# A change to a kernel

A Trainium2 kernel in raw Bass. Each change is traced through the code before it is run; then its result is given, and at the end why.

## The inputs

From the reference program:

~~~python
kernel_name = 'mk_flamingo_gated_d1_seqx_r4_92af99'
~~~

The reference program's inputs, by name, type and shape:

~~~text
x: float32 [4, 512, 512]
ctx_2048: float32 [4, 512, 512]
g_xattn: float32 [1]
g_ffn: float32 [1]
L0_xattn_Wq: float32 [512, 512]
L0_xattn_bq: float32 [512]
L0_xattn_Wk: float32 [512, 512]
L0_xattn_bk: float32 [512]
L0_xattn_Wv: float32 [512, 512]
L0_xattn_bv: float32 [512]
L0_xattn_Wo: float32 [512, 512]
L0_xattn_bo: float32 [512]
L0_ffn_weight: float32 [512, 512]
L0_ffn_scale_weight: float32 [512]
L0_ffn_bias: float32 [512]
~~~

## The kernel

This version passes the check below. Parts that the changes do not touch are left out, as marked.

~~~python
from contextlib import ExitStack
import concourse.bass as bass
from concourse import mybir
F32 = mybir.dt.float32
F32R = mybir.dt.float32r
ALU = mybir.AluOpType
ACT = mybir.ActivationFunctionType
AXIS_X = mybir.AxisListType.X
P = 128
B, S, D = 4, 512, 512
H, HD = 16, 32
KC = D // P
QH = P // HD
TILES = 2
TOK = TILES * P
CHUNKS = B * S // TOK
PER_B = S // TOK
OCT = 8
OCTS = P // OCT
PAIRS = OCT // 2
HT = H * TILES
BANK = 512
GROUPS = QH
# ... lines 24 to 35 stand in the diff
def gated_attention_kernel(nc, x, ctx_t, g_attn, g_ffn, wq_t, bq, wk_t, bk, wv_t, bv, wo_t, bo,
                           wf_t, scale, bf, v_scratch, out):
    stack = ExitStack()
    with stack:
        def sb(name, shape, dt=F32):
            return stack.enter_context(nc.sbuf_tensor(name, shape, dt))
        def psum(name, banks=1):
            return stack.enter_context(nc.psum_tensor(name, [P, banks * BANK], F32))
        def sem(name):
            return stack.enter_context(nc.semaphore(name))
        weights = {n: sb(f"{n}_parts", [P, 2, KC, D], F32R) for n in ("wv", "wq", "wk", "wo", "wf")}
        ident = sb("ident", [P, P])
        same_token = sb("same_token", [P, OCT])
        bq_col, bk_col = sb("bq_col", [P, KC]), sb("bk_col", [P, KC])
        bv_row, bo_row, bf_row = sb("bv_row", [P, D]), sb("bo_row", [P, D]), sb("bf_row", [P, D])
        scale_row = sb("scale_row", [P, D])
        gates = sb("gates", [P, 2])
        tanh_g = sb("tanh_g", [P, 2])
        minus_half = sb("minus_half", [P, TILES])
        x_norm = sb("x_norm", [P, TILES, D])
        x_res = sb("x_res", [P, TILES, D])
        stats = [sb(f"stats{i}", [P, TILES, 6]) for i in (1, 2)]
        moments = [sb(f"moments{i}", [P, TILES, 2]) for i in (1, 2)]
        var_eps = [sb(f"var_eps{i}", [P, TILES]) for i in (1, 2)]
        rstd = [sb(f"rstd{i}", [P, TILES]) for i in (1, 2)]
        ctx_raw = sb("ctx_raw", [P, KC, TOK])
        ctx_parts = sb("ctx_parts", [P, 2, KC, TOK], F32R)
        xa_parts = sb("xa_parts", [P, 2, KC, TOK], F32R)
        x2_parts = sb("x2_parts", [P, 2, KC, TOK], F32R)
        q_t, k_t = sb("q_t", [P, GROUPS, KC, GT]), sb("k_t", [P, GROUPS, KC, GT])
        v_or_norm = sb("v_or_norm", [P, TILES, D])
        v_rows = x2_norm = v_or_norm
        q_pad = sb("q_pad", [P, GROUPS, QH, KC, GT])
        k_rows = sb("k_rows", [P, QH, KC, GT])
        k_keys = sb("k_keys", [P, GT, H])
        v_keys = sb("v_keys", [P, TILES * OCTS, HD])
        turned = sb("turned", [P, OCTS, 2, 2, H])
        peak = sb("peak", [P, OCTS, 2])
        probs = sb("probs", [P, OCTS, 2, H])
        total = sb("total", [P, OCTS, 2])
        inv_total = sb("inv_total", [P, OCTS, 2])
# ... lines 77 to 82 stand in the diff
        w_raw = [w.rearrange("p (k n) -> p k n", k=KC) for w in (
            spread_flat[:, 0], spread_flat[:, 1], late[:].rearrange("p a n -> p (a n)"))]
        acc = [psum(f"acc{i}") for i in range(2)]
        turn_ps = [psum(f"turn_ps{i}") for i in range(2)]
        score_ps = [psum(f"score_ps{i}") for i in range(2)]
        attn_ps = psum("attn_ps", 2)
        last_tile = ((acc[1], slice(0, D // 2)), (attn_ps, slice(D // 2, D)))
        biases_in, bv_in, consts_in = sem("biases_in"), sem("bv_in"), sem("consts_in")
        x_in, res_in, ctx_in = sem("x_in"), sem("res_in"), sem("ctx_in")
        q_moved, k_moved, k_laid = sem("q_moved"), sem("k_moved"), sem("k_laid")
        q_saved = sem("q_saved")
# ... lines 94 to 99 stand in the diff
        ctx0_lo = sem("ctx0_lo")
        w_scaled, w_hi, w_lo = sem("w_scaled"), sem("w_hi"), sem("w_lo")
        v_mm, q_mm, k_mm, o_mm, f_mm = (sem(n) for n in ("v_mm", "q_mm", "k_mm", "o_mm", "f_mm"))
        score_mm, attn_mm, x1_turned, x2_turned = (
            sem(n) for n in ("score_mm", "attn_mm", "x1_turned", "x2_turned"))
        v_out, q_out, k_out, o_out, f_out, a_out = (
            sem(n) for n in ("v_out", "q_out", "k_out", "o_out", "f_out", "a_out"))
        x1_hi, x1_lo, x2_hi, x2_lo, ctx_hi, ctx_lo, at_hi, at_lo = (
# ... lines 108 to 114 stand in the diff
        n_rstd = [sem(f"n{i}_rstd") for i in (1, 2)]
        n_done = [sem(f"n{i}_done") for i in (1, 2)]
        res_biased, x2_biased = sem("res_biased"), sem("x2_biased")
        q_scratch = nc.dram_tensor("q_scratch", (P, KC * TOK), F32, kind="Internal").ap()
        k_scratch = nc.dram_tensor("k_scratch", (P, KC * TOK), F32, kind="Internal").ap()
        x_rows = x.rearrange("b s d -> (b s) d")
        out_rows = out.rearrange("b s d -> (b s) d")
        def tiles_of(rows, c):
            return rows[bass.ds(c * TOK, TOK), :].rearrange("(t p) n -> p t n", p=P)
        def by_rows(w):
            return w.rearrange("(k p) n -> p k n", p=P)
        W_ORDER = [("wk", wk_t, 0, (0, P, D // 2)), ("wq", wq_t, 1, (0, D // 2)), ("wv", wv_t, 2, (0, D // 2)),
                   ("wo", wo_t, 0, (0, D // 2)), ("wf", wf_t, 2, (0, D // 2))]
        WK, WQ, WV, WO, WF = range(len(W_ORDER))
# ... lines 129 to 134 stand in the diff
        block = stack.enter_context(nc.Block())
        def steps(engine, step, ahead=2):
            step(0)
            step(1)
            with engine.Fori(2, CHUNKS - ahead) as i:
                step(i)
            for i in range(CHUNKS - ahead, CHUNKS + 1):
                step(i)
        def exists(c):
            return not isinstance(c, int) or 0 <= c < CHUNKS
        def first(c):
# ... lines 146 to 155 stand in the diff
                reached(sp, x1_turned, TILES * c)
                sp.sem_inc(sp_passed, 1)
                sp.dma_start(x_norm[:], tiles_of(x_rows, c)).then_inc(x_in, DMA)
            def load_res(c):
                reached(sp, o_out, TILES * c)
                sp.sem_inc(sp_passed, 1)
                sp.dma_start(x_res[:], tiles_of(x_rows, c)).then_inc(res_in, DMA)
            def load_ctx(c):
                reached(sp, ctx_lo, c)
                if isinstance(c, int) and c == 1:
                    sp.wait_ge(ctx0_lo, 1)
                sp.sem_inc(sp_passed, 1)
                sp.dma_start(ctx_raw[:], ctx_t[:, bass.ds(c * TOK, TOK)].rearrange(
                    "(k p) n -> p k n", p=P)).then_inc(ctx_in, DMA)
            def save_q(c):
                sp.wait_ge(q_out, KC * (c + 1))
                reached(sp, q_moved, DMA * GROUPS * c)
# ... lines 173 to 182 left out
            def save_k(c):
                sp.wait_ge(k_out, KC * (c + 1))
                reached(sp, k_moved, DMA * GROUPS * c)
                sp.sem_inc(sp_passed, 1)
                sp.dma_start(k_scratch[:], k_t[:].rearrange("p t m n -> p (t m n)")).then_inc(k_saved, DMA)
            def load_k(c):
                sp.wait_ge(k_saved, DMA * (c + 1))
                sp.sem_inc(sp_passed, 1)
                reached(sp, k_laid, c)
                for t in range(GROUPS):
                    sp.dma_start(k_rows[HD * t:HD * (t + 1)].rearrange("p q m n -> p q (m n)"),
                                 k_scratch[:].rearrange("(q d) (t x) -> t d q x", q=QH, t=GROUPS)[t]
# ... lines 195 to 198 left out
                sp.dma_start(tiles_of(v_scratch, c), v_rows[:]).then_inc(v_saved, DMA)
            def load_v(c):
                sp.wait_ge(v_saved, DMA * (c + 1))
                reached(sp, attn_mm, 2 * c)
# ... lines 203 to 216 stand in the diff
                    if W_ORDER[m][2] == slot:
                        sp.wait_ge(w_lo, pieces_to(m, len(W_ORDER[m][3]) - 1))
                sp.dma_start(piece(w_raw[slot], n, j), piece(by_rows(w), n, j)).then_inc(w_in[n, j], DMA)
            load_ctx(0)
# ... lines 221 to 240 left out
            load_w(WF, 0)
            load_w(WF, 1)
            sp.dma_start(scale_row[:], scale.partition_broadcast(P)).then_inc(consts_in, DMA)
            for n_gate, dram in enumerate((g_attn, g_ffn)):
                sp.dma_start(gates[:, n_gate:n_gate + 1], dram.partition_broadcast(P)).then_inc(consts_in, DMA)
            for row, dram in ((bo_row, bo), (bf_row, bf)):
                sp.dma_start(row[:], dram.partition_broadcast(P)).then_inc(consts_in, DMA)
            load_v(0)
# ... lines 249 to 257 stand in the diff
                    save_k(i + 1)
                    load_k(i + 1)
                    save_q(i + 1)
                    load_q(i + 1)
                if exists(i + 1):
                    save_v(i + 1)
                if exists(i - 1) and not late_f(i - 1):
                    save_y(i - 1)
                if exists(i + 1):
                    load_v(i + 1)
                if exists(i + 3):
                    load_x(i + 3)
# ... lines 270 to 276 stand in the diff
                if user in ("v", "o", "f"):
                    pe.wait_ge({"v": v_out, "o": o_out, "f": f_out}[user], TILES * c + b + 1)
                elif user:
                    pe.wait_ge({"q": q_out, "k": k_out}[user], KC * c + 2 * (b + 1))
            def product(dst, left, right, low_ready=None):
                terms = [(k, a, b) for a, b in ((HI, HI), (HI, LO), (LO, HI)) for k in range(KC)]
                for n, (k, a, b) in enumerate(terms):
                    if low_ready and (k, a) == (0, LO):
# ... lines 285 to 295 stand in the diff
            def cols_layer(w, parts, done, prev, prev_c, w_new=None, between=None):
                for b in range(2):
                    bank_free(prev, prev_c, b)
                    for m in (2 * b, 2 * b + 1):
                        if between and m == 2:
                            between()
                        if w_new is not None and P * m in W_ORDER[w_new][3]:
                            pe.wait_ge(w_lo, pieces_to(w_new, W_ORDER[w_new][3].index(P * m)))
                        last = product(acc[b][:, TOK * (m % 2):TOK * (m % 2 + 1)],
                                       lambda a, k: weights[w][:, a, k, P * m:P * (m + 1)],
                                       lambda c, k: parts[:, c, k, :])
                    last.then_inc(done, 1)
            def turn(src, done, t):
                for k in range(KC):
                    last = pe.transpose(turn_ps[t][:, P * k:P * (k + 1)], src[:, t, P * k:P * (k + 1)], ident[:])
                last.then_inc(done, 1)
            def turn_x1(c, prev):
# ... lines 313 to 316 left out
            def turn_x2(c, prev, tiles=range(TILES)):
                for t in tiles:
                    pe.wait_ge(n_done[1], TILES * c + t + 1)
                    prev(t)
                    turn(x2_norm, x2_turned, t)
            def x1_read(c):
                return lambda t: pe.wait_ge(x1_lo, TILES * c + t + 1)
            def x2_read(c):
                return lambda t: pe.wait_ge(x2_lo, TILES * c + t + 1)
            def v_layer(c):
                rows_layer(ctx_parts, "wv", v_mm, lambda t: bank_free("q", c, t))
            def q_layer(c, w_new=None):
                pe.wait_ge(x1_lo, TILES * (c + 1))
                cols_layer("wq", xa_parts, q_mm, "k", c, w_new)
            def k_layer(c, prev, prev_c, w_new=None, between=None):
                pe.wait_ge(ctx_lo, c + 1)
                cols_layer("wk", ctx_parts, k_mm, prev, prev_c, w_new, between)
            def o_layer(c, prev, prev_c):
                def high_ready(t):
# ... lines 336 to 350 stand in the diff
                for b in range(2):
                    reached(pe, s_turned, 2 * c if isinstance(c, int) and c == 0 else 2 * c - 1 + b)
                    for o in range(ROUNDS_A_BANK):
                        for pair in range(PAIRS):
                            n = PAIRS * (ROUNDS_A_BANK * b + o) + pair
                            last = pe.matmul(
                                score_ps[b][HD * pair:HD * (pair + 1), P * o:P * (o + 1)],
                                k_keys[:, 2 * n:2 * n + 2].rearrange("p s g -> p (s g)"),
                                q_pad[:].rearrange("p t q m (n s) -> p (t q m) n s", s=2)[:, :, n],
                                start=True, stop=True)
                    last.then_inc(score_mm, 1)
            def attend(c):
# ... lines 363 to 369 stand in the diff
                            last = pe.matmul(
                                attn_ps[HD * t:HD * (t + 1), P * eight:P * (eight + 1)],
                                v_keys[:, GT // OCT * t + eight, :],
                                spread[:, GROUPS // TILES * eight + t // TILES, H * (t % TILES):H * (t % TILES + 1), :],
                                start=True, stop=True)
                    last.then_inc(attn_mm, 1)
            def keep_clock(count):
                for _ in range(count):
                    pe.matmul(score_ps[0][:, :P], ident[:], ident[:], start=True, stop=True)
            pe.wait_ge(consts_made, 1)
            keep_clock(WARM[0])
            pe.wait_ge(ctx0_lo, 1)
            k_layer(0, None, 0, w_new=WK, between=lambda: turn_x1(0, lambda t: None))
            q_layer(0, w_new=WQ)
            pe.wait_ge(w_lo, pieces_to(WV, 1))
            v_layer(0)
# ... lines 386 to 439 stand in the diff
                high(ctx_parts[:, HI], ctx_raw[:]).then_inc(ctx_hi, 1)
# ... lines 441 to 446 stand in the diff
                    if m % 2 == 0:
                        act.wait_ge(ready, 2 * c + m // 2 + 1)
                    nc.scalar.activation(
                        dst[:, :, m, :],
                        acc[m // 2][:, TOK * (m % 2):TOK * (m % 2 + 1)].rearrange("p (t n) -> p t n", t=GROUPS),
                        ACT.Identity, bias=bias[:, m:m + 1]).then_inc(done, 1)
# ... lines 453 to 456 left out
            def lay_keys(c):
                act.wait_ge(k_moved, DMA * GROUPS * (c + 1))
                reached(act, score_mm, 2 * c)
                nc.scalar.activation(k_keys[:].rearrange("p n (m q) -> p n m q", q=QH),
                                     k_rows[:].rearrange("p q m n -> p n m q"), ACT.Identity).then_inc(k_laid, 1)
            def attn_copy(c, tile):
                if tile == 0:
                    act.wait_ge(attn_mm, 2 * (c + 1))
# ... lines 465 to 481 stand in the diff
                name, _, slot, _ = W_ORDER[n]
                if n == WF:
                    act.wait_ge(w_scaled, j + 1)
# ... lines 485 to 496 left out
            w_high(WO, 0)
            w_high(WO, 1)
            ctx_high(1)
# ... lines 500 to 507 stand in the diff
                    k_bias(i + 1)
                if first(i):
                    act.wait_ge(consts_in, 5 * DMA)
                    nc.scalar.activation(tanh_g[:], gates[:], ACT.Tanh).then_inc(gates_done, 1)
                if exists(i + 1):
                    q_bias(i + 1)
                if first(i):
                    w_high(WF, 0)
                    w_high(WF, 1)
                if exists(i):
                    attn_copy(i, 0)
# ... lines 519 to 529 stand in the diff
            steps(act, scalar_step)
        @block.vector
        def _(dve):
            def low(dst, src, hi):
                return nc.vector.tensor_tensor(dst, src, hi.bitcast(F32), ALU.subtract)
            def turned_lo(parts, hi_done, done, c, tiles=range(TILES)):
                for t in tiles:
                    dve.wait_ge(hi_done, TILES * c + t + 1)
                    n = slice(P * t, P * (t + 1))
                    low(parts[:, LO, :, n], turn_ps[t][:].rearrange("p (k n) -> p k n", k=KC),
                        parts[:, HI, :, n]).then_inc(done, 1)
            def row_stats(which, src, c, t):
                if which == 0 and t == 0:
                    dve.wait_ge(x_in, DMA * (c + 1))
                if which == 1:
                    dve.wait_ge(o_out, TILES * c + t + 1)
                nc.vector.bn_stats(stats[which][:, t, :], src[:, t, :]).then_inc(n_stats[which], 1)
            def variance(which, c, tiles):
                done = TILES * c + tiles[-1] + 1
                dve.wait_ge(n_stats[which], done)
                dve.sem_inc(dve_passed, 1)
                for t in tiles:
                    nc.vector.bn_aggr(moments[which][:, t, :], stats[which][:, t, :]).then_inc(n_aggr[which], 1)
                dve.wait_ge(n_aggr[which], done)
                t = slice(tiles[0], tiles[-1] + 1)
                nc.vector.tensor_scalar(var_eps[which][:, t], moments[which][:, t, 1], EPS, None,
                                        ALU.add).then_inc(n_eps[which], len(tiles))
            def norm_stats(which, src, c, tiles=(0, 1)):
                for t in tiles:
                    row_stats(which, src, c, t)
                variance(which, c, tiles)
            def norm_apply(which, src, dst, c, tiles=(0, 1)):
                dve.wait_ge(n_rstd[which], TILES * c + tiles[-1] + 1)
                for t in tiles:
                    nc.vector.tensor_scalar(dst[:, t, :], src[:, t, :], moments[which][:, t, 0:1],
# ... lines 565 to 575 stand in the diff
                nc.vector.tensor_tensor(raw, raw, scale_row[:, D // 2 * j:D // 2 * (j + 1)].unsqueeze(1)
                                        .broadcast_to([P, KC, D // 2]), ALU.mult).then_inc(w_scaled, 1)
            def w_low(n, j):
                name, _, slot, _ = W_ORDER[n]
                dve.wait_ge(w_hi, pieces_to(n, j))
                low(piece(weights[name][:, LO], n, j), piece(w_raw[slot], n, j),
                    piece(weights[name][:, HI], n, j)).then_inc(w_lo, 1)
            def v_bias(c, t):
                dve.wait_ge(v_mm, TILES * c + t + 1)
                if exists(c - 2):
                    dve.wait_ge(x2_turned, TILES * (c - 1))
                else:
                    reached(dve, v_saved, DMA * c)
                nc.vector.tensor_tensor(v_rows[:, t, :], acc[t][:], bv_row[:], ALU.add).then_inc(v_out, 1)
            def scores_turn(c):
                flat = turned[:].rearrange("p o a b g -> p (o a b g)")
                for b in range(2):
                    dve.wait_ge(score_mm, 2 * c + b + 1)
                    nc.vector.transpose(
                        flat[:, BANK * b:BANK * (b + 1)].rearrange("p (e s x) -> p e s x", s=2, x=HT),
                        score_ps[b][:].rearrange("p (e x s) -> p e s x", x=HT, s=2)).then_inc(s_turned, 1)
            def own(token):
                return turned[:, :, token, token, :]
            def softmax_a(c):
                dve.wait_ge(s_turned, 2 * (c + 1))
                for s in range(2):
                    nc.vector.tensor_reduce(peak[:, :, s], own(s), AXIS_X, ALU.max).then_inc(s_peak, 1)
                for s in range(2):
                    dve.wait_ge(s_peak, 2 * c + s + 1)
                    last = nc.vector.tensor_tensor(probs[:, :, s, :], own(s),
                                                   peak[:, :, s].unsqueeze(2).broadcast_to([P, OCTS, H]),
                                                   ALU.subtract)
                last.then_inc(s_sub, 1)
            def softmax_b(c):
                dve.wait_ge(s_exp, c + 1)
                nc.vector.tensor_reduce(total[:], probs[:], AXIS_X, ALU.add).then_inc(s_total, 1)
# ... lines 612 to 614 left out
                nc.vector.tensor_tensor(probs[:], probs[:], inv_total[:].unsqueeze(3).broadcast_to([P, OCTS, 2, H]),
                                        ALU.mult).then_inc(s_probs, 1)
                dve.wait_ge(s_probs, c + 1)
                nc.vector.transpose(probs_t[:].rearrange("p o c -> p (o c)"),
                                    probs[:].rearrange("p o s g -> p (o s g)")).then_inc(s_back, 1)
# ... lines 620 to 626 stand in the diff
                    same_token[:].unsqueeze(1).broadcast_to([P, n * HT, OCT]), ALU.mult).then_inc(spread_dve, 1)
            def attn_low(c, t):
# ... lines 629 to 646 stand in the diff
            w_low(WK, 0)
            w_low(WK, 1)
            norm_stats(0, x_norm, 0)
            norm_apply(0, x_norm, x_norm, 0)
# ... lines 651 to 656 left out
            norm_stats(0, x_norm, 1)
            norm_apply(0, x_norm, x_norm, 1)
# ... lines 659 to 664 left out
            def vector_step(i):
# ... lines 666 to 683 left out
                if first(i):
# ... lines 685 to 688 left out
                    for row, n in ((bo_row, 0), (bf_row, 1)):
                        nc.vector.tensor_scalar(row[:], row[:], tanh_g[:, n:n + 1], None,
                                                ALU.mult).then_inc(rows_scaled, 1)
                if exists(i - 1):
                    for t in range(TILES):
                        second_stats(i - 1, t)
                        second_apply(i - 1, t)
                if exists(i + 2):
                    norm_stats(0, x_norm, i + 2)
                    if first(i):
                        w_low(WF, 0)
                        w_low(WF, 1)
                    norm_apply(0, x_norm, x_norm, i + 2)
                if exists(i - 1):
                    turned_lo(x2_parts, x2_hi, x2_lo, i - 1)
                v_bias(i + 1, 0)
                v_bias(i + 1, 1)
                if not late_f(i - 1):
                    attn_low(i, 0)
                    attn_low(i, 1)
                    if exists(i - 1):
                        f_residual(i - 1, 0)
                        f_residual(i - 1, 1)
            def last_softmax_step(i):
                attn_low(i - 1, 0)
# ... lines 714 to 740 stand in the diff
            steps(dve, vector_step)
        @block.gpsimd
        def _(pool):
            def root(which, c, first=0, count=TILES):
                t = slice(first, first + count)
                pool.wait_ge(n_eps[which], TILES * c + first + count)
                nc.gpsimd.tensor_tensor(rstd[which][:, t], var_eps[which][:, t], minus_half[:, t],
                                        ALU.pow).then_inc(n_rstd[which], count)
            def ctx_low(c, first_k=0):
                pool.wait_ge(ctx_hi, c + 1)
                k = slice(first_k, KC)
                nc.gpsimd.tensor_tensor(ctx_parts[:, LO, k], ctx_raw[:, k], ctx_parts[:, HI, k].bitcast(F32),
                                        ALU.subtract).then_inc(ctx_lo, 1)
            def res_bias(c):
                pool.wait_ge(res_in, DMA * (c + 1))
                for t in range(TILES):
                    nc.gpsimd.tensor_tensor(x_res[:, t, :], x_res[:, t, :], bo_row[:], ALU.add
                                            ).then_inc(res_biased, 1)
# ... lines 759 to 775 stand in the diff
            nc.gpsimd.memset(same_token[:], 1.0).then_inc(made, 1)
            nc.gpsimd.memset(minus_half[:], -0.5).then_inc(made, 1)
            pool.wait_ge(made, 3)
            nc.gpsimd.affine_select(out=ident[:], in_=ident[:], compare_op=ALU.not_equal, fill=1.0, base=0,
                                    pattern=[[-1, P]], channel_multiplier=1).then_inc(consts_made, 1)
            nc.gpsimd.affine_select(out=same_token[:], in_=same_token[:], compare_op=ALU.is_ge, fill=0.0, base=0,
                                    pattern=[[-H, OCT]], channel_multiplier=1).then_inc(made, 1)
            pool.wait_ge(made, 4)
            nc.gpsimd.affine_select(out=same_token[:], in_=same_token[:], compare_op=ALU.is_ge, fill=0.0,
                                    base=H - 1, pattern=[[H, OCT]], channel_multiplier=-1).then_inc(consts_made, 1)
            ctx_low(0, KC // 2)
            root(0, 0)
            nc.gpsimd.memset(q_pad[:], 0.0).then_inc(zeroed, 1)
            root(0, 1)
            ctx_low(1)
# ... lines 791 to 797 stand in the diff
                    root(1, i - 1, 1, 1)
                if exists(i + 2):
                    root(0, i + 2)
                if exists(i - 1):
                    x2_bias(i - 1)
                if exists(i):
                    if first(i):
# ... lines 805 to 809 left out
def kernel(**inputs):
# ... lines 811 to 815 left out
    def cols(v):
# ... lines 817 to 837 left out
~~~

## The check

Each version is built for the chip and then run in the instruction-level simulator with its race detector on. The run must end, and the outputs must be finite and agree with the reference within bounds. A version can fail by a data race, a semaphore race, a deadlock, NaN or inf, wrong values, a read of memory that it has not written, or a refusal by the build. The simulator fills memory that was never written with NaN and refuses most reads of bytes that still belong to an earlier tile.

## Change 1, to the kernel above

~~~diff
--- before.py
+++ after.py
@@ -24,12 +24,12 @@
 GT = TOK // GROUPS
 ROUNDS_A_BANK = BANK // (2 * GROUPS * H)
 POOL_OCTS = 6
-LAST_POOL_OCTS = 8
+ACT_TOKENS = OCT // 2
 EPS = 1e-5
 HI, LO = 0, 1
 DMA = 16
 MOVES = GROUPS * QH
-WARM = (12, 6, 0, 2, 4, 3)
+WARM = (12, 6)
 def reached(engine, semaphore, value):
     if not (isinstance(value, int) and value <= 0):
         engine.wait_ge(semaphore, value)
@@ -77,6 +77,7 @@
         probs_t = sb("probs_t", [P, OCTS, HT])
         spread = sb("spread", [P, OCTS, HT, OCT])
         late = sb("late", [P, 2, TOK * KC])
+        x2_spare = sb("x2_spare", [P, TILES, D])
         attn_t = late[:, 0].rearrange("p (k n) -> p k n", k=KC)
         x2 = late[:, 1].rearrange("p (t n) -> p t n", t=TILES)
         spread_flat = spread[:].rearrange("p o h t -> p (o h t)").rearrange("p (s w) -> p s w", s=2)
@@ -94,6 +95,7 @@
         k_saved = sem("k_saved")
         v_saved, v_in = sem("v_saved"), sem("v_in")
         y_saved = [sem(f"y_saved{t}") for t in range(TILES)]
+        y_spare_saved = sem("y_spare_saved")
         sp_passed, dve_passed = sem("sp_passed"), sem("dve_passed")
         zeroed, consts_made, gates_done, rows_scaled = (
             sem("zeroed"), sem("consts_made"), sem("gates_done"), sem("rows_scaled"))
@@ -108,7 +110,8 @@
             sem(n) for n in ("x1_hi", "x1_lo", "x2_hi", "x2_lo", "ctx_hi", "ctx_lo", "at_hi", "at_lo"))
         s_turned, s_peak, s_sub, s_exp, s_total, s_inv, s_probs, s_back = (
             sem(n) for n in ("s_turned", "s_peak", "s_sub", "s_exp", "s_total", "s_inv", "s_probs", "s_back"))
-        spread_dve, spread_pool = sem("spread_dve"), sem("spread_pool")
+        spread_dve, spread_pool, spread_act = sem("spread_dve"), sem("spread_pool"), sem("spread_act")
+        a_out_dve = sem("a_out_dve")
         n_stats = [sem(f"n{i}_stats") for i in (1, 2)]
         n_aggr = [sem(f"n{i}_aggr") for i in (1, 2)]
         n_eps = [sem(f"n{i}_eps") for i in (1, 2)]
@@ -129,6 +132,10 @@
         def piece(w, n, j):
             starts = (*W_ORDER[n][3], D)
             return w[:, :, starts[j]:starts[j + 1]]
+        def attn_rows(t, q):
+            return attn_t[HD * q:HD * (q + 1), :, GT * t:GT * (t + 1)].rearrange("p m (o e) -> p m o e", e=OCT)
+        def attn_block(t, q):
+            return attn_ps[HD * t:HD * (t + 1), :].rearrange("p (o q m e) -> p q m o e", q=QH, m=KC, e=OCT)[:, q]
         def pieces_to(n, j):
             return sum(len(W_ORDER[m][3]) for m in range(n)) + j + 1
         w_in = {(n, j): sem(f"{w[0]}_in{j}") for n, w in enumerate(W_ORDER) for j in range(len(w[3]))}
@@ -146,10 +153,21 @@
             return isinstance(c, int) and c == 0
         def final(c):
             return isinstance(c, int) and c == CHUNKS - 1
-        def pool_octs(c):
-            return LAST_POOL_OCTS if final(c) else POOL_OCTS
         def late_f(c):
             return isinstance(c, int) and c == CHUNKS - 3
+        def x2_of(c):
+            return x2_spare if isinstance(c, int) and c == CHUNKS - 2 else x2
+        def f_banks(c, t):
+            if final(c) and t == TILES - 1:
+                return last_tile
+            if isinstance(c, int) and c >= CHUNKS - 3:
+                return ((score_ps[t], slice(0, D)),)
+            return ((acc[t], slice(0, D)),)
+        def groups_of(c, tile, engine):
+            each = GROUPS // TILES
+            if not final(c):
+                return range(tile * each, (tile + 1) * each) if engine == "act" else ()
+            return (tile * each + (0 if engine == "act" else 1),)
         @block.sync
         def _(sp):
             def load_x(c):
@@ -203,14 +221,13 @@
                 sp.sem_inc(sp_passed, 1)
                 sp.dma_start(v_keys[:], v_scratch[bass.ds(c * TOK, TOK), :].rearrange(
                     "(o t) (g d) -> (t g) o d", t=OCT, d=HD)).then_inc(v_in, DMA)
-            def save_y(c):
-                for t in range(TILES):
-                    for n, (_, cols) in enumerate(
-                            last_tile if final(c) and t == TILES - 1 else ((None, slice(0, D)),)):
+            def save_y(c, tiles=range(TILES)):
+                for t in tiles:
+                    for n, (_, cols) in enumerate(f_banks(c, t)):
                         sp.wait_ge(f_out, TILES * c + t + n + 1)
                         sp.sem_inc(sp_passed, 1)
-                        sp.dma_start(out_rows[bass.ds(c * TOK + P * t, P), cols], x2[:, t, cols]
-                                     ).then_inc(y_saved[t], DMA)
+                        sp.dma_start(out_rows[bass.ds(c * TOK + P * t, P), cols], x2_of(c)[:, t, cols]
+                                     ).then_inc(y_saved[t] if x2_of(c) is x2 else y_spare_saved, DMA)
             def load_w(n, j):
                 _, w, slot, _ = W_ORDER[n]
                 for m in range(n):
@@ -249,9 +266,11 @@
             load_x(2)
             def sync_step(i):
                 if late_f(i - 2):
-                    save_y(i - 2)
+                    save_y(i - 2, (0,))
                 if exists(i):
                     load_res(i)
+                if late_f(i - 2):
+                    save_y(i - 2, (1,))
                 if exists(i + 2):
                     load_ctx(i + 2)
                 if exists(i + 1):
@@ -270,7 +289,8 @@
             steps(sp, sync_step, ahead=3)
             sp.wait_ge(v_saved, DMA * CHUNKS)
             for t in range(TILES):
-                sp.wait_ge(y_saved[t], DMA * (CHUNKS + (len(last_tile) - 1 if t == TILES - 1 else 0)))
+                sp.wait_ge(y_saved[t], DMA * (CHUNKS - 1 + (len(last_tile) - 1 if t == TILES - 1 else 0)))
+            sp.wait_ge(y_spare_saved, DMA * TILES)
         @block.tensor
         def _(pe):
             def bank_free(user, c, b):
@@ -285,11 +305,11 @@
                         low_ready()
                     last = pe.matmul(dst, left(a, k), right(b, k), start=(n == 0), stop=(n == len(terms) - 1))
                 return last
-            def rows_layer(parts, w, done, high_ready, low_ready=None, halves=False):
-                for t in range(TILES):
+            def rows_layer(parts, w, done, high_ready, low_ready=None, banks=lambda t: ((acc[t], slice(0, D)),),
+                           tiles=range(TILES)):
+                for t in tiles:
                     high_ready(t)
-                    for n, (bank, cols) in enumerate(
-                            last_tile if halves and t == TILES - 1 else ((acc[t], slice(0, D)),)):
+                    for n, (bank, cols) in enumerate(banks(t)):
                         product(bank[:, cols], lambda a, k: parts[:, a, k, P * t:P * (t + 1)],
                                 lambda b, k: weights[w][:, b, k, cols],
                                 (lambda: low_ready(t)) if low_ready and n == 0 else None).then_inc(done, 1)
@@ -336,15 +356,26 @@
                     pe.wait_ge(at_hi, TILES * c + t + 1)
                     bank_free(prev, prev_c, t)
                 rows_layer(xa_parts, "wo", o_mm, high_ready, lambda t: pe.wait_ge(at_lo, TILES * c + t + 1))
-            def f_layer(c, prev, prev_c, in_tile_0=None):
+            def f_layer(c, prev, prev_c):
                 def high_ready(t):
                     pe.wait_ge(x2_hi, TILES * c + t + 1)
                     bank_free(prev, prev_c, t)
+                rows_layer(x2_parts, "wf", f_mm, high_ready, lambda t: pe.wait_ge(x2_lo, TILES * c + t + 1))
+            def late_f_tile(c, t, within=None):
+                def high_ready(t):
+                    pe.wait_ge(x2_hi, TILES * c + t + 1)
+                    if late_f(c):
+                        pe.wait_ge(s_turned, TILES * (CHUNKS - 1) + t + 1)
+                    elif final(c) and t == TILES - 1:
+                        pe.wait_ge(o_out, TILES * CHUNKS)
+                        pe.wait_ge(at_hi, TILES * CHUNKS)
+                    else:
+                        pe.wait_ge(f_out, TILES * (c - 1) + t + 1)
                 def low_ready(t):
-                    if in_tile_0 and t == 0:
-                        in_tile_0()
+                    if within:
+                        within()
                     pe.wait_ge(x2_lo, TILES * c + t + 1)
-                rows_layer(x2_parts, "wf", f_mm, high_ready, low_ready, halves=final(c))
+                rows_layer(x2_parts, "wf", f_mm, high_ready, low_ready, lambda t: f_banks(c, t), (t,))
             def score(c):
                 pe.wait_ge(q_moved, DMA * GROUPS * (c + 1))
                 pe.wait_ge(k_laid, c + 1)
@@ -363,7 +394,11 @@
                 pe.wait_ge(v_in, DMA * (c + 1))
                 reached(pe, a_out, MOVES * c)
                 for b, spread_done in enumerate((spread_dve, spread_pool)):
-                    pe.wait_ge(spread_done, c + 1)
+                    if final(c) and b == 0:
+                        pe.wait_ge(spread_dve, c + 1)
+                        pe.wait_ge(spread_act, 1)
+                    elif not final(c):
+                        pe.wait_ge(spread_done, c + 1)
                     for o in range(ROUNDS_A_BANK):
                         for t in range(GROUPS):
                             eight = ROUNDS_A_BANK * b + o
@@ -386,54 +421,60 @@
             turn_x1(1, x1_read(0))
             keep_clock(WARM[1])
             def tensor_step(i):
-                if exists(i):
-                    score(i)
-                if late_f(i - 2):
-                    f_layer(i - 2, "v", i)
+                if final(i - 1):
+                    return last_tensor_step(i)
+                score(i)
+                if final(i):
+                    late_f_tile(i - 2, 0)
+                    o_layer(i - 1, "v", i)
+                    late_f_tile(i - 2, 1)
+                    turn_x2(i - 1, x2_read(i - 2), (0,))
+                    attend(i)
+                    return
                 if exists(i - 1):
                     if not exists(i - 2):
                         pe.wait_ge(w_lo, pieces_to(WO, 1))
                     o_layer(i - 1, *(("f", i - 2) if exists(i - 2) else ("v", i)))
-                if exists(i + 1):
-                    k_layer(i + 1, *(("o", i - 1) if exists(i - 1) else ("v", i)))
-                    q_layer(i + 1)
-                if exists(i):
-                    attend(i)
-                if exists(i + 1):
-                    if exists(i - 1):
-                        turn_x2(i - 1, x1_read(i + 1))
-                    v_layer(i + 1)
-                    if exists(i - 1) and not late_f(i - 1):
-                        if not exists(i - 2):
-                            pe.wait_ge(w_lo, pieces_to(WF, 1))
-                        f_layer(i - 1, "v", i + 1)
-                else:
-                    keep_clock(WARM[2 * (i - CHUNKS) + 4])
-                    turn_x2(i - 1, x2_read(i - 2), (0,))
-                    keep_clock(WARM[2 * (i - CHUNKS) + 5])
-                    f_layer(i - 1, "o", i - 1, lambda: turn_x2(i - 1, x2_read(i - 2), (1,)))
+                k_layer(i + 1, *(("o", i - 1) if exists(i - 1) else ("v", i)))
+                q_layer(i + 1)
+                attend(i)
+                if exists(i - 1):
+                    turn_x2(i - 1, x1_read(i + 1))
+                v_layer(i + 1)
+                if exists(i - 1) and not late_f(i - 1):
+                    if not exists(i - 2):
+                        pe.wait_ge(w_lo, pieces_to(WF, 1))
+                    f_layer(i - 1, "v", i + 1)
                 if exists(i + 2):
                     turn_x1(i + 2, x2_read(i - 1) if exists(i - 1) else x1_read(i + 1))
+            def last_tensor_step(i):
+                late_f_tile(i - 2, 0, lambda: turn_x2(i - 2, x2_read(i - 3), (1,)))
+                o_layer(i - 1, "o", i - 2)
+                late_f_tile(i - 2, 1, lambda: turn_x2(i - 1, x2_read(i - 2), (0,)))
+                late_f_tile(i - 1, 0, lambda: turn_x2(i - 1, x2_read(i - 2), (1,)))
+                late_f_tile(i - 1, 1)
             steps(pe, tensor_step)
         @block.scalar
         def _(act):
             def high(dst, src):
                 return nc.scalar.activation(dst, src, ACT.Identity)
-            def turned_hi(parts, ready, done, c, free):
-                for t in range(TILES):
+            def turned_hi(parts, ready, done, c, free, tiles=range(TILES)):
+                for t in tiles:
                     act.wait_ge(ready, TILES * c + t + 1)
-                    free()
+                    free(t)
                     high(parts[:, HI, :, P * t:P * (t + 1)],
                          turn_ps[t][:].rearrange("p (k n) -> p k n", k=KC)).then_inc(done, 1)
             def x1_high(c):
-                def free():
+                def free(t):
                     if exists(c - 2):
                         act.wait_ge(o_mm, TILES * (c - 1))
                     else:
                         reached(act, q_mm, 2 * c)
                 turned_hi(xa_parts, x1_turned, x1_hi, c, free)
-            def x2_high(c):
-                turned_hi(x2_parts, x2_turned, x2_hi, c, lambda: reached(act, f_mm, TILES * c))
+            def x2_high(c, tiles=range(TILES)):
+                def free(t):
+                    reached(act, f_mm, TILES * (c - 1) + t + 1 if isinstance(c, int) and c > 0 else TILES * c)
+                turned_hi(x2_parts, x2_turned, x2_hi, c, free, tiles)
             def ctx_high(c):
                 act.wait_ge(ctx_in, DMA * (c + 1))
                 reached(act, v_mm, 2 * c)
@@ -441,6 +482,13 @@
             def exp(c):
                 act.wait_ge(s_sub, c + 1)
                 nc.scalar.activation(probs[:], probs[:], ACT.Exp).then_inc(s_exp, 1)
+            def spread_some(c):
+                act.wait_ge(s_back, c + 1)
+                act.wait_ge(attn_mm, 2 * c)
+                for e in range(ACT_TOKENS):
+                    last = nc.scalar.activation(spread[:, :, :, e], probs_t[:], ACT.Identity,
+                                                scale=same_token[:, e:e + 1])
+                last.then_inc(spread_act, 1)
             def cols_bias(c, dst, bias, ready, taken, each, done):
                 reached(act, taken, each * c)
                 for m in range(KC):
@@ -465,17 +513,17 @@
                     reached(act, at_lo, TILES * c)
                     if first(c):
                         act.wait_ge(w_lo, pieces_to(WF, 1))
-                for t in range(tile * GROUPS // TILES, (tile + 1) * GROUPS // TILES):
+                for t in groups_of(c, tile, "act"):
                     for q in range(QH):
-                        nc.scalar.activation(
-                            attn_t[HD * q:HD * (q + 1), :, GT * t:GT * (t + 1)]
-                            .rearrange("p m (o e) -> p m o e", e=OCT),
-                            attn_ps[HD * t:HD * (t + 1), :].rearrange(
-                                "p (o q m e) -> p q m o e", q=QH, m=KC, e=OCT)[:, q], ACT.Identity).then_inc(a_out, 1)
+                        nc.scalar.activation(attn_rows(t, q), attn_block(t, q), ACT.Identity).then_inc(a_out, 1)
             def attn_high(c, tile):
                 if tile == 0:
                     act.wait_ge(q_mm, 2 * (c + 2) if exists(c + 1) else 2 * CHUNKS)
-                act.wait_ge(a_out, MOVES * c + MOVES // TILES * (tile + 1))
+                if final(c):
+                    act.wait_ge(a_out, MOVES * c + QH * (tile + 1))
+                    act.wait_ge(a_out_dve, QH * (tile + 1))
+                else:
+                    act.wait_ge(a_out, MOVES * c + MOVES // TILES * (tile + 1))
                 high(xa_parts[:, HI, :, P * tile:P * (tile + 1)],
                      attn_t[:, :, P * tile:P * (tile + 1)]).then_inc(at_hi, 1)
             def w_high(n, j):
@@ -500,8 +548,19 @@
             x1_high(1)
             lay_keys(0)
             def scalar_step(i):
-                if exists(i):
-                    exp(i)
+                if final(i - 1):
+                    x2_high(i - 1)
+                    return
+                exp(i)
+                if final(i):
+                    spread_some(i)
+                    x2_high(i - 1, (0,))
+                    attn_copy(i, 0)
+                    attn_high(i, 0)
+                    attn_copy(i, 1)
+                    attn_high(i, 1)
+                    x2_high(i - 1, (1,))
+                    return
                 if exists(i + 1):
                     if not first(i):
                         x1_high(i + 1)
@@ -519,11 +578,11 @@
                 if exists(i - 1):
                     x2_high(i - 1)
                 if exists(i):
-                    attn_copy(i, 1)
+                    attn_high(i, 0)
                 if exists(i + 1):
                     lay_keys(i + 1)
                 if exists(i):
-                    attn_high(i, 0)
+                    attn_copy(i, 1)
                     attn_high(i, 1)
                 if exists(i + 2):
                     ctx_high(i + 2)
@@ -565,11 +624,11 @@
                                             rstd[which][:, t:t + 1], ALU.subtract, ALU.mult
                                             ).then_inc(n_done[which], 1)
             def second_stats(c, t):
-                norm_stats(1, x2, c, (t,))
+                norm_stats(1, x2_of(c), c, (t,))
             def second_apply(c, t):
                 if t == 0:
                     dve.wait_ge(v_saved, DMA * (c + 2 if exists(c + 1) else CHUNKS))
-                norm_apply(1, x2, x2_norm, c, (t,))
+                norm_apply(1, x2_of(c), x2_norm, c, (t,))
             def scale_w(j):
                 dve.wait_ge(w_in[WF, j], DMA)
                 raw = piece(w_raw[W_ORDER[WF][2]], WF, j)
@@ -620,7 +679,15 @@
             def spread_first(c):
                 dve.wait_ge(s_back, c + 1)
                 reached(dve, attn_mm, 2 * c)
-                n = OCTS - pool_octs(c)
+                if final(c):
+                    nc.vector.tensor_tensor(
+                        spread[:, :, :, ACT_TOKENS:].rearrange("p o h t -> p (o h) t"),
+                        probs_t[:].rearrange("p o h -> p (o h)").unsqueeze(2).broadcast_to(
+                            [P, OCTS * HT, OCT - ACT_TOKENS]),
+                        same_token[:, ACT_TOKENS:].unsqueeze(1).broadcast_to([P, OCTS * HT, OCT - ACT_TOKENS]),
+                        ALU.mult).then_inc(spread_dve, 1)
+                    return
+                n = OCTS - POOL_OCTS
                 nc.vector.tensor_tensor(
                     spread[:, :n].rearrange("p o h t -> p (o h) t"),
                     probs_t[:, :n].rearrange("p o h -> p (o h)").unsqueeze(2).broadcast_to([P, n * HT, OCT]),
@@ -629,18 +696,25 @@
                 dve.wait_ge(at_hi, TILES * c + t + 1)
                 n = slice(P * t, P * (t + 1))
                 low(xa_parts[:, LO, :, n], attn_t[:, :, n], xa_parts[:, HI, :, n]).then_inc(at_lo, 1)
+            def attn_some(c, tile):
+                if tile == 0:
+                    dve.wait_ge(attn_mm, 2 * (c + 1))
+                    dve.wait_ge(at_lo, TILES * c)
+                for t in groups_of(c, tile, "dve"):
+                    for q in range(QH):
+                        nc.vector.tensor_copy(attn_rows(t, q), attn_block(t, q)).then_inc(a_out_dve, 1)
             def f_residual(c, t):
                 dve.wait_ge(x2_biased, TILES * c + t + 1)
-                for n, (bank, cols) in enumerate(
-                        last_tile if final(c) and t == TILES - 1 else ((acc[t], slice(0, D)),)):
+                for n, (bank, cols) in enumerate(f_banks(c, t)):
                     dve.wait_ge(f_mm, TILES * c + t + n + 1)
-                    nc.vector.scalar_tensor_tensor(x2[:, t, cols], bank[:, cols], tanh_g[:, 1:2], x2[:, t, cols],
-                                                   ALU.mult, ALU.add).then_inc(f_out, 1)
+                    nc.vector.scalar_tensor_tensor(x2_of(c)[:, t, cols], bank[:, cols], tanh_g[:, 1:2],
+                                                   x2_of(c)[:, t, cols], ALU.mult, ALU.add).then_inc(f_out, 1)
             def o_residual(c, t):
-                reached(dve, y_saved[t], DMA * c)
+                if x2_of(c) is x2:
+                    reached(dve, y_saved[t], DMA * (c - 1 if final(c) else c))
                 dve.wait_ge(o_mm, TILES * c + t + 1)
                 dve.wait_ge(res_biased, TILES * c + t + 1)
-                nc.vector.scalar_tensor_tensor(x2[:, t, :], acc[t][:], tanh_g[:, 0:1], x_res[:, t, :],
+                nc.vector.scalar_tensor_tensor(x2_of(c)[:, t, :], acc[t][:], tanh_g[:, 0:1], x_res[:, t, :],
                                                ALU.mult, ALU.add).then_inc(o_out, 1)
             dve.wait_ge(ctx_hi, 1)
             low(ctx_parts[:, LO, :KC // 2], ctx_raw[:, :KC // 2], ctx_parts[:, HI, :KC // 2]).then_inc(ctx0_lo, 1)
@@ -714,27 +788,30 @@
                 attn_low(i - 1, 1)
                 f_residual(i - 2, 0)
                 softmax_b(i)
-                f_residual(i - 2, 1)
-                spread_first(i)
                 o_residual(i - 1, 0)
                 second_stats(i - 1, 0)
+                spread_first(i)
+                second_apply(i - 1, 0)
                 o_residual(i - 1, 1)
-                second_apply(i - 1, 0)
                 second_stats(i - 1, 1)
                 turned_lo(x2_parts, x2_hi, x2_lo, i - 1, (0,))
                 second_apply(i - 1, 1)
+                f_residual(i - 2, 1)
+                attn_some(i, 0)
+                attn_some(i, 1)
+                attn_low(i, 0)
+                f_residual(i - 1, 0)
+                attn_low(i, 1)
                 turned_lo(x2_parts, x2_hi, x2_lo, i - 1, (1,))
-                for t in range(TILES):
-                    f_residual(i - 1, t)
-                    attn_low(i, t)
             def last_step(i):
                 o_residual(i - 1, 0)
                 second_stats(i - 1, 0)
                 second_apply(i - 1, 0)
                 o_residual(i - 1, 1)
                 second_stats(i - 1, 1)
+                second_apply(i - 1, 1)
                 turned_lo(x2_parts, x2_hi, x2_lo, i - 1, (0,))
-                second_apply(i - 1, 1)
+                f_residual(i - 2, 1)
                 turned_lo(x2_parts, x2_hi, x2_lo, i - 1, (1,))
                 f_residual(i - 1, 0)
                 f_residual(i - 1, 1)
@@ -759,17 +836,17 @@
             def x2_bias(c):
                 for t in range(TILES):
                     pool.wait_ge(n_done[1], TILES * c + t + 1)
-                    nc.gpsimd.tensor_tensor(x2[:, t, :], x2[:, t, :], bf_row[:], ALU.add
+                    nc.gpsimd.tensor_tensor(x2_of(c)[:, t, :], x2_of(c)[:, t, :], bf_row[:], ALU.add
                                             ).then_inc(x2_biased, 1)
             def spread_last(c):
                 pool.wait_ge(s_back, c + 1)
                 reached(pool, attn_mm, 2 * c)
-                first = OCTS - pool_octs(c)
+                first = OCTS - POOL_OCTS
                 nc.gpsimd.tensor_tensor(
                     spread[:, first:].rearrange("p o h t -> p (o h) t"),
                     probs_t[:, first:].rearrange("p o h -> p (o h)").unsqueeze(2).broadcast_to(
-                        [P, pool_octs(c) * HT, OCT]),
-                    same_token[:].unsqueeze(1).broadcast_to([P, pool_octs(c) * HT, OCT]),
+                        [P, POOL_OCTS * HT, OCT]),
+                    same_token[:].unsqueeze(1).broadcast_to([P, POOL_OCTS * HT, OCT]),
                     ALU.mult).then_inc(spread_pool, 1)
             made = sem("made")
             nc.gpsimd.memset(ident[:], 0.0).then_inc(made, 1)
@@ -791,7 +868,7 @@
             pool.wait_ge(w_lo, pieces_to(WO, 1))
             pool.wait_ge(consts_made, 2)
             def pool_step(i):
-                if exists(i):
+                if exists(i) and not final(i):
                     spread_last(i)
                 if exists(i - 1):
                     root(1, i - 1, 0, 1)
~~~

### Trace

1. Hunks in order.
 - Constants: `ACT_TOKENS` = 4, `WARM` has two entries.
 - `x2_spare` [P,2,512]; semaphores `y_spare_saved`, `spread_act`, `a_out_dve`.
 - Helpers `attn_rows`, `attn_block`, `x2_of`, `f_banks`, `groups_of`.
 - Sync: `save_y` by tile, split around `load_res` at step 7; new final waits.
 - Tensor: `rows_layer` banks, `late_f_tile`, `attend` waits, steps 7 and 8 rewritten.
 - Scalar: `x2_high` by tile, `spread_some`, `attn_copy`/`attn_high` reordered.
 - Vector: `spread_first` for the last chunk, `attn_some`, `f_residual`/`o_residual` on `x2_of`, tail order.
 - GpSimd: `x2_bias` on `x2_of`, no `spread_last` at step 7.

2. Sizes: CHUNKS=8, TOK=256, GROUPS=4, GT=64, MOVES=16. SBUF bytes per partition: weights 81920, split parts 24576, `q_pad` 16384, `spread` 16384, `late` 8192, `q_t`/`k_t` 8192, four bias and scale rows 8192, nine 4096 buffers 36864, small ones about 5.2K, for about 205.9K bytes with the 4096 of `x2_spare`. About 208 KiB (212992) is usable, so it fits. PSUM stays at 8 banks.

3. Are the special chunks always reached with integer indices? The `Fori` covers i=2..5 on PE, so i-1 ≤ 4; steps 6, 7, 8 are Python ints. Chunks 5, 6, 7 of the f layer appear only as ints. The unguarded `k_layer(i + 1)` reaches 7 at i=6. Holds.

4. Score banks for the late f tiles. `late_f_tile(5, t)` waits `s_turned` ≥ 15+t, meaning `scores_turn(7)` has read bank t. `late_f_tile(6, t)` waits `f_out` ≥ 11+t, the readout of (5,t). (7,0) waits `f_out` ≥ 13. (7,1) goes to `acc[1]` and `attn_ps`: `o_out` ≥ 16 frees `acc[1]`; `at_hi` ≥ 16 follows `a_out` ≥ 120 and `a_out_dve` ≥ 8, covering every read of `attn_ps`. Each bank has its reader retired.

5. acc banks: `o_layer(6, "v", 7)` waits `v_out` 15, 16, and the f layer of 5 no longer sits between. `o_layer(7, "o", 6)` waits `o_out` 13, 14. Closed.

6. Does `attn_high(7, 0)` overwrite `xa_parts` while `o_layer(6)` reads it? Its printed wait is only `q_mm` ≥ 16, met early. Before it on ACT, however, `x2_high(6, (0,))` waits `x2_turned` ≥ 13 and `attn_copy(7, 0)` waits `attn_mm` ≥ 16. On PE both follow the whole of `o_layer(6)`, and the Trainium skill (TensorE page) states matmuls start and complete in program order. The LO writes wait for `at_hi`. Closed by `act.wait_ge(attn_mm, 2 * (c + 1))`.

7. `x2_parts`: `x2_high(6, t)` waits `f_mm` ≥ 11+t, exactly tile (5,t), and the tile slices are separate. Chunk 7 waits 13 and 14. LO writes follow `x2_hi`. `turn_ps`: turn (6,t) waits `x2_lo` ≥ 11+t, turn (7,t) waits 13+t, and no `turn_x1(8)` intervenes.

8. Can ACT and DVE collide in `attn_ps` for chunk 7? ACT takes groups 0 and 2, DVE 1 and 3; group t is partitions 32t..32t+31. The two engines never share a quadrant, and the Trainium skill (PSUM page) says different quadrants of one bank run clean. Writes to `attn_t` use separate columns 64t. Shapes are [32,4,8,8] on both sides, fp32 PSUM to SBUF, legal on Vector. The old `attn_t` readers retire through `at_lo` ≥ 14. Counts: four copies per engine per tile, matching `MOVES * c + QH * (tile + 1)` = 116, 120 and `a_out_dve` = 4, 8.

9. `spread` for chunk 7: ACT writes tokens 0..3 over all 16 octs, DVE tokens 4..7, together all of it. Both wait `s_back` ≥ 8 and `attn_mm` ≥ 14, which retires attend(6) and its pool writes. `scale=same_token[:, e:e+1]` gives the same product; `same_token` was finished before pool's first spread, behind `attn_mm`. Does attend's second half miss a wait? `elif not final(c)` skips b=1, but b=0 already waited for both producers. `spread_dve` reaches 8, `spread_act` 1; ACT is FIFO, so the increment on the last of four stands for all.

10. `x2_spare`: `o_residual(6, t)` writes it first, then stats, apply, `x2_bias(6)` after `n_done` 13+t, `f_residual(6)` after `x2_biased`, then `save_y(6)` after `f_out` 13, 14. All use `x2_of(6)`. Chunk 7 returns to `x2`: `y_saved[t]` ≥ 16*6=96 is exactly chunks 0..5. Final totals: `y_saved[0]` 7 saves, `y_saved[1]` 8, spare 2; the waits are 112, 128, 32. No partial wait sees two DMAs in flight on one semaphore.

11. Is there a cycle at step 7? SP: save (5,0) needs `f_out` 11; `load_res(7)` needs `o_out` 14; save (5,1) needs 12. DVE does f(5,0), o(6,0), o(6,1), f(5,1), none needing those loads. ACT `x2_high(6,0)` needs turn (6,0), which needs `second_apply(6,0)`, whose root is in `pool_step(7)`. DVE `turned_lo(6,(0,))` needs it and gets it. `attn_some` gets `attn_mm` 16, since attend(7) needs spreads issued earlier. `f_residual(6,0)` needs `f_mm` 13; tile (6,0) needs `n_done` 14, which precedes it on DVE. Final `turned_lo(6,(1,))` needs ACT after `attn_high(7,1)`, which needs only `a_out_dve` 8. Clear.

12. Step 8: PE tile (6,1) holds turn (7,0), needing `n_done` 15 from the first lines of `last_step`; its `f_mm` 14 serves both `x2_high(7,1)` and `f_residual(6,1)`. Tile (7,0) holds turn (7,1), needing `n_done` 16, issued before `turned_lo(7,(0,))`. `f_residual(6,1)` comes before `turned_lo(7,(1,))`, and its matmul waits on nothing later. `save_y(6)` waits `f_out` 14 with nothing needed behind it. Clear.

13. `x2_norm`: `second_apply(7, t)` overwrites chunk 6 rows. DVE has already passed `x2_hi` 14, which follows `x2_turned` 14. Closed.

14. Middle steps on ACT: `attn_high(i, 0)` now precedes `lay_keys` and `attn_copy(i, 1)`. It needs `a_out` 16i+8, from `attn_copy(i, 0)`, and `q_mm`, issued on PE before attend(i). `lay_keys(i + 1)` needs `score_mm` and key moves that do not depend on tile 1. No cycle.

15. The placement of `scores_turn(7)` and the dispatch to the tail functions are in left-out lines; the printed code is consistent with them before `last_softmax_step`. The riskiest new access is the attention split write into `xa_parts` behind `o_layer(6)`, closed by the `attn_mm` wait plus PE order. No fault was found, so the forecast is a pass.

Verdict before the run: it passes the check (chance of passing: 87 in 100).

### Result

The version passed the check. It also gave the right result on a Trainium2 chip.

## Why change 1 passed

A near version failed with a data race:

~~~text
PsumBankConflict: PSUM bank conflict (core 0): DVE READ(attn_ps) and the earlier Activation READ(attn_ps) both use PSUM bank 6, partitions 0-31, and nothing orders them: the earlier instruction is Activation instruction #260 and engine DVE is only synchronized with Activation instructions through #259.
Prior Instruction I-2243 : ACT Activation wait:S[at_lo]>=14 out=[dt.float32@late_set:[[2048, 32], [256, 4], [1, 64]]] in=[dt.float32@attn_ps_set:[[1024, 32], [8, 4], [128, 8], [1, 8]], 0, 1, 0] func=ActivationFunctionType.Identity  update:S[a_out]++1
[cut]
~~~

From that version to this one:

~~~diff
--- before.py
+++ after.py
@@ -164,9 +164,9 @@
                 return ((score_ps[t], slice(0, D)),)
             return ((acc[t], slice(0, D)),)
-        def copies(c, tile, engine):
+        def groups_of(c, tile, engine):
+            each = GROUPS // TILES
             if not final(c):
-                return range(QH) if engine == "act" else ()
-            own = 3 if tile == 0 else 2
-            return range(own) if engine == "act" else range(own, QH)
+                return range(tile * each, (tile + 1) * each) if engine == "act" else ()
+            return (tile * each + (0 if engine == "act" else 1),)
         @block.sync
         def _(sp):
@@ -514,6 +514,6 @@
                     if first(c):
                         act.wait_ge(w_lo, pieces_to(WF, 1))
-                for t in range(tile * GROUPS // TILES, (tile + 1) * GROUPS // TILES):
-                    for q in copies(c, tile, "act"):
+                for t in groups_of(c, tile, "act"):
+                    for q in range(QH):
                         nc.scalar.activation(attn_rows(t, q), attn_block(t, q), ACT.Identity).then_inc(a_out, 1)
             def attn_high(c, tile):
@@ -521,6 +521,6 @@
                     act.wait_ge(q_mm, 2 * (c + 2) if exists(c + 1) else 2 * CHUNKS)
                 if final(c):
-                    act.wait_ge(a_out, MOVES * c + sum(2 * len(copies(c, t, "act")) for t in range(tile + 1)))
-                    act.wait_ge(a_out_dve, sum(2 * len(copies(c, t, "dve")) for t in range(tile + 1)))
+                    act.wait_ge(a_out, MOVES * c + QH * (tile + 1))
+                    act.wait_ge(a_out_dve, QH * (tile + 1))
                 else:
                     act.wait_ge(a_out, MOVES * c + MOVES // TILES * (tile + 1))
@@ -701,6 +701,6 @@
                     dve.wait_ge(attn_mm, 2 * (c + 1))
                     dve.wait_ge(at_lo, TILES * c)
-                for t in range(tile * GROUPS // TILES, (tile + 1) * GROUPS // TILES):
-                    for q in copies(c, tile, "dve"):
+                for t in groups_of(c, tile, "dve"):
+                    for q in range(QH):
                         nc.vector.tensor_copy(attn_rows(t, q), attn_block(t, q)).then_inc(a_out_dve, 1)
             def f_residual(c, t):
~~~

The easiest place to break was chunk 7's copy out of `attn_ps`, which ACT and DVE now share. Both wait for `attn_mm` ≥ 16, and nothing orders them against each other while they copy the same tile.

`return (tile * each + (0 if engine == "act" else 1),)` gives ACT groups 0 and 2 and DVE groups 1 and 3. Through `attn_ps[HD * t:HD * (t + 1), :]`, with `HD` = 32, ACT reads partitions 0-31 and 64-95, and DVE reads 32-63 and 96-127. The engines share banks but never a bank and quadrant.

The near version split by `q` inside each group: for tile 0, ACT took `q` 0 to 2 and DVE took `q` 3. Both engines therefore read partitions 0-31 of bank 6. The message names exactly that pair: a DVE read against the ACT copy that updates `a_out`, with DVE synchronized only through ACT instruction #259 while the copy is #260. Different columns do not help.

The deciding rule is in the message and in the Trainium skill's PSUM page: two engines on one bank × quadrant must be ordered, reads against reads included, while different quadrants run clean. The near version on a chip: not run. This version also gave the right result on a chip.

The counts follow the split: `a_out` 116 and 120, `a_out_dve` 4 and 8, so each half is complete before `attn_high` reads it.

The trace in hindsight. Step 8 decided it: group t is partitions 32t..32t+31, so "The two engines never share a quadrant"; its counts recount correctly. Step 15 ranks the `xa_parts` write as riskiest, though the near fault lay in step 8's access.

Step 6 is false in "Its printed wait is only `q_mm` ≥ 16": `attn_high(7, 0)` also waits `a_out` ≥ 116 and `a_out_dve` ≥ 4. Its closure stands. Step 11 is false in "which needs only `a_out_dve` 8": `attn_high(7, 1)` also waits `a_out` ≥ 120, and the copies before it wait `attn_mm` ≥ 16 and `at_lo` ≥ 14. The cycle check stands.

Steps 11 and 15 rested on left-out lines for the placement of `scores_turn(7)` and the dispatch to the tail functions; the pass settles that doubt for the simulator.

To carry over. When a PSUM readout is split between ScalarE and VectorE without ordering, work out the bank and 32-partition quadrant of each engine's accesses; disjoint columns of one bank and quadrant still conflict, even for two reads.
